# A change to a kernel

A Trainium2 kernel in raw Bass. Each change is traced through the code before it is run; then its result is given, and at the end why.

## The inputs

From the reference program:

~~~python
kernel_name = 'mk_adaln_d2_jaxref_r8_11a483'
~~~

The reference program's inputs, by name, type and shape:

~~~text
L0_attn_inputs: float32 [8, 1024, 128]
L0_attn_Wq: float32 [128, 32]
L0_attn_Wk: float32 [128, 32]
L0_attn_Wvdown: float32 [128, 32]
L0_attn_Wvup: float32 [32, 128]
L0_ffn_Wg: float32 [128, 128]
L0_ffn_bg: float32 [128]
L0_ffn_We: float32 [8, 128, 128]
L0_ffn_be: float32 [8, 128]
L0_c: float32 [8, 128]
L0_wmod: float32 [128, 768]
L1_attn_Wq: float32 [128, 128]
L1_attn_Wk: float32 [128, 128]
L1_attn_Wv: float32 [128, 128]
L1_attn_Wout: float32 [128, 128]
L1_attn_bout: float32 [128]
L1_ffn_W1: float32 [8, 512, 128]
L1_ffn_b1: float32 [8, 512]
L1_ffn_W2: float32 [8, 128, 512]
L1_ffn_b2: float32 [8, 128]
L1_c: float32 [8, 128]
L1_wmod: float32 [128, 768]
~~~

## The kernel

This version passes the check below. Parts that the changes do not touch are left out, as marked.

~~~python
import numpy as np
import concourse.bass as bass
import concourse.mybir as mybir
F32 = mybir.dt.float32
BF16 = mybir.dt.bfloat16
U32 = mybir.dt.uint32
ALU = mybir.AluOpType
ACT = mybir.ActivationFunctionType
AX = mybir.AxisListType
P = 128
B, N, C = 8, 1024, 128
T = N // P
D0 = 32
EXPERTS = 8
HEADS, DH = 16, 8
INTER = 512
KC = INTER // P
BANK = 512
HALVES = N // BANK
EPS = 1e-5
NEG = float(np.finfo(np.float32).min)
PARTS = 3
# ... lines 23 to 28 stand in the diff
GROUP = 2
GROUPS = HEADS // 2 // GROUP
SLOTS = 3
VW = DH + 1
# ... lines 33 to 37 left out
def chunks(i):
    return [(c, min(BANK, (i + 1) * P - c)) for c in range(0, (i + 1) * P, BANK)]
def blocks(i):
# ... lines 41 to 49 stand in the diff
        if 1 <= n < T + 1:
            out += [(1, ("softmax", n - 1))]
# ... lines 52 to 58 left out
def half_line(half):
    first = 4 * half
    out = [(0, ("stats", 1, half, 0)), (1, ("stats", 1, half, 1)), (1, ("apply", 1, half)), (3, ("channels", 1, half)),
           (2, ("wg", half)), (1, ("top", half, 0)), (1, ("top", half, 1)), (1, ("index", half, 0)), (1, ("index", half, 1)),
           (0, ("gating", half, 0)), (1, ("onehot", half)), (0, ("gating", half, 1)), (1, ("onehotT", half)), (1, ("over_gating", half)),
           (0, ("masks_out", half)), (3, ("masks_load", half)), (6, ("hm", first)), (1, ("hm", first + 1)), (1, ("moe_a", first))]
    for t in range(first, first + 4):
        out += [(1, ("moe_a", t))] if t > first else []
# ... lines 67 to 73 stand in the diff
             (2, ("wout_mm", 0)), (1, ("wout_mm", 1)), (1, ("stats_b", 0, 0)), (1, ("stats_b", 0, 1)), (1, ("stats_b", 1, 0)),
             (0, ("apply_b", 0)), (1, ("stats_b", 1, 1)), (1, ("apply_b", 1)), (1, ("x_wff",)), (1, ("channels_b", 0)), (1, ("ffn", 0)),
             (1, ("channels_b", 1)), (1, ("ffn", 1))]
NM_LINE = [(0, ("maxima",)), (1, ("nm_split",)), (5, ("nm",))]
# ... lines 78 to 83 stand in the diff
FRONT_FROM, WEIGHTS_FROM, BACK_FROM, LOAD_BEFORE = -2 * LEAD - 64, 90, 4, 11
WORK = {"gates": 5, "channels": 6, "g0": 9, "v0": 11, "scores": 8, "transpose_p": 6, "wg": 11, "onehotT": 4, "moe_a": 11,
        "moe": 10, "qk1": 11, "v1": 11, "nm": 1, "w2T": 6, "wff_a": 10, "wff": 12, "wout_mm": 11, "channels_b": 6, "ffn": 11}
# ... lines 87 to 98 left out
        self.at, self.start, self.behind = 0, start, behind
# ... lines 100 to 111 left out
        if held is None and all(line.done() for line in until):
# ... lines 113 to 151 left out
        self.bank, self.filled, self.by, self.emptied, self.before = bank, filled, by, emptied, before
def side_table(first, plan, last):
    table, held, counts, filled = {}, {}, {"act": 0, "dve": 0}, 0
    steps = [s for at in sorted(plan) for s in plan[at]]
    for stages, banks in ((first, 2 * BUFFERS + 1), (steps, 1), (last, 2 * BUFFERS + 1)):
        n = 0
        for stage in stages:
            by = EMPTIED_BY.get(stage[0])
            if by:
                counts[by] += 1
                filled += 1
                bank = n % banks
# ... lines 164 to 176 left out
class Engine:
    def __init__(self, e, own):
        self.e, self.own, self.count, self.waited = e, own, 0, {}
    def wait_ge(self, sem, value):
        if value > self.waited.get(sem.name, 0):
            self.waited[sem.name] = value
            self.e.wait_ge(sem, value)
    def tally(self, instruction):
        instruction.then_inc(self.own, 1)
        self.count += 1
# ... lines 187 to 196 stand in the diff
w12_in wout x_bias sums_in numer_in recip over_sums_out over_sums_in numer stats_b small_b xn_b x_wff out0 out1""".split()
def build(nc, ctx, x_in, Wq0, Wk0, Wvdown, Wvup, Wg, bg, We, be, c0, wmod0,
          Wq1, Wk1, Wv1, Wout, bout, W1, b1, W2, b2, c1, wmod1, consts, select, out):
    S = {name: ctx.enter_context(nc.semaphore(name)) for name in SEMAPHORES}
    first, plan, last = make_plan()
    side, before_steps = side_table(first, plan, last)
# ... lines 203 to 206 left out
    side_psum = ctx.enter_context(nc.psum_tensor("side_psum", [P, BANK], F32))
    buffers = [ctx.enter_context(nc.psum_tensor(f"buffer{i}", [P, 2, BANK], F32)) for i in range(BUFFERS)]
    psum = [side_psum[:, :], *(t[:, h, :] for t in buffers for h in range(2))]
    const_sb = sb("consts", [P, 2 * P + EXPERTS])
    ident, tril, iota8 = const_sb[:, 0:P], const_sb[:, P:2 * P], const_sb[:, 2 * P:]
    ident_bf = sb("ident_bf", [P, P], BF16)
    minus_half = sb("minus_half", [P, T])
    wqk0, a0 = sb("wqk0", [C, 2, D0]), sb("a0", [C, C])
    wv0 = sb("wv0", [C, C])
    wg, we = sb("wg", [C, C]), sb("we", [C, EXPERTS, C])
    bg_rows, bout_rows = sb("bg_rows", [P, C]), sb("bout_rows", [P, C])
    be3 = sb("be3", [PARTS * EXPERTS, C], BF16)
    wT1 = sb("wT1", [P, 4, P])
    b1_nat, b1T, b2_sb = sb("b1_nat", [B * KC, P]), sb("b1T", [P, B * KC]), sb("b2_sb", [B, C])
    cT = sb("cT", [C, 2, B])
    modT = sb("modT", [C, 2, 4, B])
    gate_sb = sb("gate_sb", [B, 4, C])
    gates = [sb(f"gates{i}", [P, 4, C]) for i in range(3)]
# ... lines 225 to 229 left out
    wv0b = sb("wv0b", [C, C])
    qk1_parts = [sb("q1_parts", [P, PARTS, N], BF16), sb("k1_parts", [P, PARTS, N], BF16)]
    hT0, g0 = sb("hT0", [C, N]), sb("g0", [C, N])
    rest, q1_rest = sb("rest", [P, N]), sb("q1_rest", [P, N])
    v0 = sb("v0", [P, T, C + 1])
# ... lines 235 to 237 left out
    nm0, rs0 = sb("nm0", [P, T]), sb("rs0", [P, T])
# ... lines 239 to 243 left out
    onehotT = sb("onehotT", [PARTS * EXPERTS, N], BF16)
    masks = sb("masks", [C, EXPERTS, N], BF16)
    hm = [sb(f"hm{i}", [C, EXPERTS, P]) for i in range(2)]
    q_ops = sb("q_ops", [P, SLOTS, GROUP, N], BF16)
    k_ops = sb("k_ops", [P, SLOTS, GROUP, N], BF16)
    v1 = [sb(f"v1_{i}", [P, T, HEADS, VW]) for i in range(2)]
    p_sb = [sb(f"p{i}", [P, 2, BANK]) for i in range(4)]
    mx = [sb(f"row_max{i}", [P, 2, T, HALVES]) for i in range(2)]
    nm, nm_r = sb("nm", [P, 2, T]), sb("nm_r", [P, 2, T])
# ... lines 253 to 263 left out
    wmod = [t[:, 0:6 * C].rearrange("p (j c) -> p j c", c=C) for t in (numer, over_sums)]
    w_nat = w1_sb
    gate_s = w2_sb[0:B, :].rearrange("p (j c) -> p j c", c=C)
    c_sb, c_e = (hT_b[0:B, i * 2 * C:(i + 1) * 2 * C].rearrange("p (l c) -> p l c", c=C) for i in range(2))
    wvd, wvu, wvdT = hT_b[:, 512:512 + D0], hT_b[0:D0, 640:640 + C], hT_b[0:D0, 768:768 + C]
    wqkT = xn_b[0:D0, 0:2, :]
    be_f, be_r = o_sb[0:EXPERTS, 0:C], o_sb[0:EXPERTS, C:2 * C]
# ... lines 271 to 277 stand in the diff
    def batch_row(b):
        return ident[0:B, b:b + 1].broadcast_to([B, P])
    def rows(tile):
        return tile.unsqueeze(1).broadcast_to([P, T, C])
    def two(half, part):
        return range(4 * half + 2 * part, 4 * half + 2 * part + 2)
    def halves(half):
        return slice(4 * half, 4 * half + 4), slice(half * BANK, (half + 1) * BANK)
# ... lines 286 to 292 stand in the diff
        return (S[f"{name}{half}"], 2 * b + which) if which else (S[f"{name}_attn{half}"], b + 1)
    def unit(kind, n):
        at = unit_at[kind, n]
        before = unit_order[at - BUFFERS] if at >= BUFFERS else None
# ... lines 297 to 302 stand in the diff
        e, pe = nc.tensor, Engine(nc.tensor, S["pe_own"])
        def empty(key):
            u = side[key]
            if u.before:
                pe.wait_ge(S["side_" + u.before.by], u.before.emptied)
            return psum[u.bank]
        def emptied(*key):
            u = side[key]
            pe.wait_ge(S["side_" + u.by], u.emptied)
        def four(v, weight, moving):
# ... lines 313 to 356 stand in the diff
                m = e.transpose(v[:, j * P:(j + 1) * P], xn[:, 4 * half + j, :], ident)
            m.then_inc(S["side_filled"], 1)
        def channels(b, which, half):
            v = empty(("channels", b, which, half))
            pe.wait_ge(*norm("xn", b, which, half))
# ... lines 362 to 371 stand in the diff
        def scores(b, i, c):
            v = empty(("scores", b, i, c))
            at, w = chunks(i)[c]
            emptied("channels", b, 0, c)
            emptied("g0", b, i // 4)
            e.matmul(v[:, 0:w], g0[:, i * P:(i + 1) * P], hT0[:, at:at + w], start=True, stop=True).then_inc(S["side_filled"], 1)
        def transpose_p(b, i, c):
            v = empty(("transpose_p", b, i, c))
            pe.wait_ge(S["p0"], b * T + i + 1)
# ... lines 381 to 383 left out
        def times_v_a(b, i):
# ... lines 385 to 388 left out
            pe.wait_ge(S["later"], b + 1)
# ... lines 390 to 404 left out
        def onehotT_stage(b, half):
# ... lines 406 to 419 left out
        def moe(b, t):
# ... lines 421 to 424 left out
        def qk1(b, w, half):
# ... lines 426 to 428 left out
        def v1_stage(b, half):
# ... lines 430 to 475 left out
        def max_scores(n):
            pair, i, half = n // (2 * T), n // 2 % T, n % 2
            slot, of = pair // GROUP % SLOTS, pair % GROUP
# ... lines 479 to 484 left out
        def exp_scores(n):
            pair, kb, half = n // (2 * T), n // 2 % T, n % 2
            slot, of = pair // GROUP % SLOTS, pair % GROUP
# ... lines 488 to 493 left out
        def values(step):
# ... lines 495 to 502 left out
            for hh in range(2):
                for half in range(HALVES):
                    q = 32 * (2 * hh + half)
                    m = e.matmul(pv_psum[q:q + VW, :], v1[b % 2][:, kb, 2 * hp + hh, :], p_sb[(2 * step + half) % 4][:, hh, :],
# ... lines 507 to 512 stand in the diff
            if bank:
                pe.wait_ge(S["side_" + u.by], u.emptied)
# ... lines 515 to 527 left out
    def scalar_program():
        e, act = nc.scalar, Engine(nc.scalar, S["act_own"])
        def filled(*key):
            act.wait_ge(S["side_filled"], side[key].filled)
            return psum[side[key].bank]
        def four(v):
            return v.rearrange("p (t c) -> p t c", c=C)
# ... lines 535 to 554 stand in the diff
                act.wait_ge(S["side_dve"], side["wff", b - 3].emptied)
                for half in range(HALVES):
                    act.wait_ge(S[f"x2_{half}"], b - 2)
# ... lines 558 to 564 stand in the diff
                act.wait_ge(S["side_filled"], side["v1", b - 1, half].filled)
            if which == 2:
                act.wait_ge(S["hm"], b * T + 4 * half + 4)
            block, j = divmod(which, 2)
            hT = hT_f if which else hT0
            e.activation(hT[:, halves(half)[1]], v, ACT.Identity, scale=modT[:, block, 2 * j + 1, b:b + 1],
                         bias=modT[:, block, 2 * j, b:b + 1]).then_inc(S["side_act"], 1)
        def g0_stage(b, half):
# ... lines 573 to 575 left out
            e.copy(g0[:, halves(half)[1]], v).then_inc(S["side_act"], 1)
        def v0_stage(b, half):
# ... lines 578 to 580 left out
            e.copy(v0[:, halves(half)[0], 0:C], four(v)).then_inc(S["side_act"], 1)
        def scores(b, i, c):
# ... lines 583 to 587 left out
            e.copy(s0[i % 2][:, P + at:P + at + w], v[:, 0:w]).then_inc(S["side_act"], 1)
        def exp0(b, i):
            s, n = s0[i % 2], (i + 1) * P
            start = P if i == T - 1 else 0
            act.wait_ge(S["nm0"], b * T + i + 1)
            e.activation(s[:, start:P + n], s[:, start:P + n], ACT.Exp, bias=nm0[:, i:i + 1]).then_inc(S["p0"], 1)
        def transpose_p(b, i, c):
# ... lines 595 to 598 left out
            e.copy(p0T[i % 2][:, some[0]:some[-1] + 1, :].rearrange("p k q -> p (k q)"), v[:, 0:len(some) * P]).then_inc(S["side_act"], 1)
        def gating(b, half, part):
            act.wait_ge(S[f"index{half}"], 2 * b + part + 1)
# ... lines 602 to 606 left out
        def onehotT_stage(b, half):
            v, cols = filled("onehotT", b, half), halves(half)[1]
            if b:
                act.wait_ge(S["side_filled"], side["moe", b - 1, 4 * half + 3].filled)
                act.wait_ge(S[f"masks_out{half}"], 16 * b)
            e.copy(onehotT[:, cols], v.bitcast(BF16)[0:PARTS * EXPERTS, 0:BANK]).then_inc(S["side_act"], 1)
        def moe(b, t):
            v = filled("moe", b, t)
            act.wait_ge(S[f"gp{t // 4}"], b + 1)
            act.wait_ge(S[f"gexp{t // 4}"], b + 1)
# ... lines 617 to 629 stand in the diff
            e.copy(v1[b % 2][:, halves(half)[0], :, 0:DH], v.rearrange("p (t h d) -> p t h d", t=4, d=DH)).then_inc(S["side_act"], 1)
        def nm_stage(pair):
# ... lines 632 to 634 left out
            e.copy(nm_rows[pair % 2][:, :], v).then_inc(S["side_act"], 1)
        def w2T_stage(b):
# ... lines 637 to 639 left out
            e.copy(w2T[:, :, :].rearrange("p k c -> p (k c)"), v).then_inc(S["side_act"], 1)
        def channels_b(b, half):
            v = filled("channels_b", b, half)
            act.wait_ge(S["wv0"], 1)
            if b:
# ... lines 645 to 651 stand in the diff
            act.wait_ge(S["pv_done"], step - 1)
            act.wait_ge(S["exp_filled"], n + 1)
            e.activation(p_sb[n % 4][:, :, :], unit("exp", n)[0][:, :, :], ACT.Exp).then_inc(S["exp_done"], 1)
        def copy_values(pair):
            act.wait_ge(S["pv_done"], T * (pair + 1))
            act.wait_ge(S["attention_out"], 64 * pair)
# ... lines 658 to 665 stand in the diff
            if h > 1 and h % UNITS == 1:
                copy_values(h // UNITS - 1)
# ... lines 668 to 673 left out
    def vector_program():
        e, dve = nc.vector, Engine(nc.vector, S["dve_own"])
        def after(instruction):
            dve.wait_ge(dve.own, dve.tally(instruction))
# ... lines 678 to 683 left out
        e.memset(v0[:, :, C:C + 1], 1.0).then_inc(S["v0_ones"], 1)
# ... lines 685 to 698 left out
        def stats(b, which, half, part):
            if which == 0:
                dve.wait_ge(*loaded(b))
            if which == 1:
                dve.wait_ge(S["side_dve"], side["times_v", b, 4 * half + 2 * part + 1].emptied)
# ... lines 704 to 714 left out
        for half, part in ((0, 0), (0, 1), (1, 0), (1, 1)):
            stats(0, 0, half, part)
        dve.wait_ge(S["c_exp"], 1)
        after(e.tensor_scalar(c_e[:, :, :], c_e[:, :, :], 1.0, None, ALU.add))
        after(e.reciprocal(c_e[:, :, :], c_e[:, :, :]))
# ... lines 720 to 758 stand in the diff
        def times_v(b, i):
            o, x = filled("times_v", b, i), xs[b % 4]
            after(e.reciprocal(rs0[:, i:i + 1], o[:, C:C + 1]))
            e.scalar_tensor_tensor(x[:, i, :], o[:, 0:C], rs0[:, i:i + 1], x[:, i, :], ALU.mult, ALU.add).then_inc(S["side_dve"], 1)
        def wg_stage(b, half):
            v = filled("wg", b, half)
            dve.wait_ge(S["side_filled"], side["channels", b, 1, half].filled)
            e.tensor_tensor(xn_f[:, halves(half)[0], :], four(v), bg_rows[:, :].unsqueeze(1).broadcast_to([P, 4, C]), op=ALU.add).then_inc(S["side_dve"], 1)
        def top(b, half, part):
            dve.wait_ge(S["side_dve"], side["wg", b, half].emptied)
# ... lines 769 to 771 left out
        def index(b, half, part):
            dve.wait_ge(S[f"top{half}"], 2 * b + part + 1)
# ... lines 774 to 776 left out
        def onehot_stage(b, half):
# ... lines 778 to 781 left out
            if b:
                dve.wait_ge(S["side_filled"], side["onehotT", b - 1, half].filled)
# ... lines 784 to 804 left out
        def numerators(b, half):
# ... lines 806 to 809 left out
            cols = halves(half)[1]
# ... lines 811 to 823 left out
        def ffn(b, half):
            v, x, tiles = filled("ffn", b, half), xs[b % 4], halves(half)[0]
            dve.wait_ge(S["x_wff"], b + 1)
            e.tensor_tensor(x[:, tiles, :], four(v), x[:, tiles, :], op=ALU.add).then_inc(S["side_dve"], 1)
# ... lines 828 to 847 left out
    def gpsimd_program():
# ... lines 849 to 858 stand in the diff
            after(e.tensor_scalar(sm[:, 1, tiles], mv[:, tiles, 1], 1.0, EPS, ALU.mult, ALU.add))
            e.tensor_tensor(sm[:, 2, tiles], sm[:, 1, tiles], minus_half[:, tiles], op=ALU.pow).then_inc(signal, 1)
        def norm_apply(src, xn, sm, half, small, signal):
# ... lines 862 to 866 left out
        def stats(b, which, half, part):
# ... lines 868 to 870 left out
            pool.wait_ge(*norm("stats", b, which, half))
            pool.wait_ge(*(norm("xn", b, 1, half) if which == 2 else norm("xn", b - 1, 2 * which, half)))
            mv, sm = (mv_f, sm_f) if which else (mv_attn, sm_attn)
            norm_small(mv, sm, half, norm("small", b, which, half)[0])
        def apply(b, which, half):
            if b == 0:
                return
# ... lines 878 to 884 stand in the diff
            norm_apply(xs[b % 4], xn, sm, half, norm("small", b, which, half), norm("xn", b, which, half)[0])
        stats(0, 0, 0, 1)
        stats(0, 0, 1, 1)
        def gates_stage(b):
            pool.wait_ge(S["side_act"], side["gates", b].emptied)
            pool.wait_ge(S["wv0"], 1)
# ... lines 891 to 904 stand in the diff
            if b:
                pool.wait_ge(S["side_filled"], side["times_v", b - 1, T - 1].filled)
            after(e.tensor_scalar(v0_later[:, T - 2, :], v0[:, T - 1, :], 1.0, 0.0, ALU.mult, ALU.add))
# ... lines 908 to 911 left out
            m.then_inc(S["later"], 1)
        def scores(b, i, c):
            s, n = s0[i % 2], (i + 1) * P
            if c == 0 and i < T - 1:
                before = (b, i - 2) if i >= 2 else (b - 1, i + T - 2)
                if before[0] >= 0:
                    pool.wait_ge(S["side_filled"], side["transpose_p", *before, len(blocks(before[1])) - 1].filled)
# ... lines 919 to 925 stand in the diff
            if not part:
                return
            tiles = halves(half)[0]
            pool.wait_ge(S[f"top{half}"], 2 * b + 2)
            e.tensor_scalar(ngmx[:, tiles], top8[:, tiles, 0], -1.0, 0.0, ALU.mult, ALU.add).then_inc(S[f"ngmx{half}"], 1)
        def hm_stage(b, t):
            pool.wait_ge(S["side_act"], side["channels", b, 1, t // 4].emptied)
            pool.wait_ge(S[f"masks_in{t // 4}"], 16 * (b + 1))
            if (b, t) >= (0, 2):
                before = (b, t - 2) if t >= 2 else (b - 1, t + T - 2)
                if before[0] >= 0:
                    pool.wait_ge(S["side_filled"], side["moe", *before].filled)
            cols = slice(t * P, (t + 1) * P)
            e.tensor_tensor(hm[t % 2][:, :, :], masks[:, :, cols], hT_f[:, cols].unsqueeze(1).broadcast_to([C, EXPERTS, P]),
                            op=ALU.mult).then_inc(S["hm"], 1)
        def residual(b, q):
            tiles, x = halves(q)[0], xs[b % 4]
            pool.wait_ge(S["side_act"], side["moe", b, 4 * q + 3].emptied)
            after(e.tensor_tensor(xn_f[:, tiles, :], xn_f[:, tiles, :], gates[b % 3][:, 1, :].unsqueeze(1).broadcast_to([P, 4, C]), op=ALU.mult))
            e.tensor_tensor(x[:, tiles, :], x[:, tiles, :], xn_f[:, tiles, :], op=ALU.add).then_inc(S[f"x2_{q}"], 1)
# ... lines 946 to 953 left out
        def wout_stage(b):
            gate = gates[b % 3]
# ... lines 956 to 967 left out
        def numerators(b, half):
# ... lines 969 to 972 left out
            cols = halves(half)[1]
# ... lines 974 to 986 left out
        def x_wff(b):
            x = xs[b % 4]
            pool.wait_ge(S["side_dve"], side["wff", b].emptied)
            pool.wait_ge(S["xn_b"], 2 * b + 2)
            e.tensor_tensor(x[:, :, :], x[:, :, :], rows(wff[:, 1, :]), op=ALU.add).then_inc(S["x_wff"], 1)
# ... lines 992 to 1004 left out
    def sync_program():
        e, sp = nc.sync, Engine(nc.sync, None)
        def load_x(b):
            if b >= 4:
                sp.wait_ge(S[f"out{b % 2}"], 32 * ((b - 4) // 2 + 1))
            e.dma_start(xs[b % 4][:, :, :], x_in[b].rearrange("(t p) c -> p t c", p=P)).then_inc(S[f"in_x{b % 4}"], 16)
        load_x(0)
        for dst, src in ((c_sb[:, 0, :], c0), (c_sb[:, 1, :], c1), (const_sb[:, :], consts)):
# ... lines 1013 to 1022 stand in the diff
                         (b1_nat[:, :], b1.rearrange("g (k o) -> (g k) o", o=P)), (b2_sb[:, :], b2)):
            e.dma_start(dst, src).then_inc(S["in_rest"], 16)
        load_x(1)
# ... lines 1026 to 1038 stand in the diff
            sp.wait_ge(S[f"masks_in{half}"], 16 * b)
            e.dma_start(masks_dram[:, cols], onehotT[0:EXPERTS, cols]).then_inc(S[f"masks_out{half}"], 16)
        def masks_load(b, half):
            cols = halves(half)[1]
            sp.wait_ge(S[f"masks_out{half}"], 16 * (b + 1))
            if b:
# ... lines 1045 to 1059 stand in the diff
            for hh in range(2):
                at = ROW_HALF * hh + K_MAX
                dst = q_ops[at:at + PARTS, slot, of, :].rearrange("r (i q) -> r i q", q=P)
                e.dma_start(dst, nm_rows[buf][PARTS * T * hh:PARTS * T * (hh + 1), :]).then_inc(S[f"maxima{buf}"], 16)
        def values_out(pair):
            b, hp = divmod(pair, HEADS // 2)
            sp.wait_ge(S["pv_copied"], pair + 1)
            if b >= 2:
                sp.wait_ge(S["numer_in"], 16 * (b - 1))
                sp.wait_ge(S["sums_in"], 16 * (b - 1))
            for hh in range(2):
                for half in range(HALVES):
                    q = 32 * (2 * hh + half)
                    e.dma_start(attention_dram[b % 2, 2 * hp + hh, :, halves(half)[1]], o_sb[q:q + VW, :]).then_inc(S["attention_out"], 16)
        def load_w12(b):
            if b:
                sp.wait_ge(S["side_filled"], side["wff", b - 1].filled)
            sp.wait_ge(S["wT1"], 1)
            sp.wait_ge(S["gate"], 1)
            e.dma_start(w1_sb[:, :, :], W1[b].rearrange("(k o) c -> o k c", o=P)).then_inc(S["w12_in"], 16)
            e.dma_start(w2_sb[:, :], W2[b]).then_inc(S["w12_in"], 16)
        def sums_load(b):
            sp.wait_ge(S["attention_out"], 64 * (b + 1) * HEADS // 2)
# ... lines 1083 to 1096 left out
        def ffn(b, half):
            tiles = halves(half)[0]
            sp.wait_ge(S["side_dve"], side["ffn", b, half].emptied)
# ... lines 1100 to 1119 left out
        for name, *at in last:
            if name in stages:
# ... lines 1122 to 1128 stand in the diff
    gpsimd_program()
    sync_program()
# ... lines 1131 to 1148 left out
~~~

## The check

Each version is built for the chip and then run in the instruction-level simulator with its race detector on. The run must end, and the outputs must be finite and agree with the reference within bounds. A version can fail by a data race, a semaphore race, a deadlock, NaN or inf, wrong values, a read of memory that it has not written, or a refusal by the build. The simulator fills memory that was never written with NaN and refuses most reads of bytes that still belong to an earlier tile.

## Change 1, to the kernel above

~~~diff
--- before.py
+++ after.py
@@ -23,6 +23,8 @@
 Q_PART = (0, 0, 0, 1, 1, 2)
 K_PART = (0, 1, 2, 0, 1, 0)
 PRODUCTS = len(Q_PART)
+PART_RUNS = (((0, 3, 0), (3, 5, 1), (5, 6, 2)), ((0, 3, 0), (3, 5, 0), (5, 6, 0)))
+STORES = 2 * len(PART_RUNS[0])
 K_MAX = PRODUCTS * 8
 K_EXP = K_MAX + PARTS
 ROW_HALF = 64
@@ -41,9 +43,9 @@
     some = list(range(1 if i == T - 1 else 0, i + 2))
     return [some[c:c + 4] for c in range(0, len(some), 4)]
 def front_line():
-    out = [(0, ("gates",)), (0, ("stats", 0, 0, 0)), (1, ("stats", 0, 0, 1)), (1, ("stats", 0, 1, 0)), (1, ("stats", 0, 1, 1)),
+    out = [(0, ("stats", 0, 0, 0)), (1, ("stats", 0, 0, 1)), (1, ("stats", 0, 1, 0)), (1, ("stats", 0, 1, 1)),
            (0, ("apply", 0, 0)), (2, ("apply", 0, 1)), (1, ("channels", 0, 0)), (1, ("g0", 0)), (1, ("channels", 0, 1)),
-           (1, ("g0", 1)), (1, ("v0", 0)), (1, ("v0", 1)), (0, ("later",))]
+           (1, ("g0", 1)), (1, ("gates",)), (1, ("v0", 0)), (1, ("v0", 1)), (0, ("later",))]
     for n in range(T + 3):
         if 2 <= n < T + 2:
             out += [(1, ("transpose_p", n - 2, c)) for c in range(len(blocks(n - 2)))]
@@ -67,7 +69,7 @@
         out += [(1, ("moe", t))] + ([(0, ("hm", t + 2))] if t < first + 2 else [])
     out += [(1, ("residual", half)), (2, ("stats", 2, half, 0)), (1, ("stats", 2, half, 1)), (1, ("apply", 2, half)), (3, ("channels", 2, half))]
     for w in range(2):
-        out += [(2 - w, ("qk1", w, half))] + ([(0, ("parts", w))] if half else [])
+        out += [(2 - w, ("qk1", w, half)), (0, ("parts", w, half))]
     return out + [(1, ("v1", half))]
 WEIGHTS_LINE = [(0, ("load_w12",)), (5, ("wout",)), (0, ("w2T",)), (2, ("wff_a",)), (1, ("wff",)), (1, ("x_bias",))]
 BACK_LINE = [(0, ("sums_load",)), (5, ("sums",)), (2, ("sums_out",)), (3, ("sums_in",)), (5, ("numerators", 0)), (1, ("numerators", 1)),
@@ -78,6 +80,7 @@
 EMPTIED_BY = {"gates": "act", "channels": "act", "g0": "act", "v0": "act", "scores": "act", "transpose_p": "act",
               "times_v": "dve", "wg": "dve", "onehotT": "act", "moe": "act", "qk1": "act", "v1": "act",
               "w2T": "act", "wff": "dve", "wout_mm": "dve", "channels_b": "act", "ffn": "dve", "nm": "act"}
+ZERO_TEST_ON_DVE = 2
 ON_DVE = {"stats", "softmax", "times_v", "wg", "top", "index", "onehot", "over_gating", "wff", "wout_mm", "stats_b", "ffn", "maxima"}
 ON_ACT = {"exp0", "gating"} | {name for name, by in EMPTIED_BY.items() if by == "act"} - {"nm"}
 SPLIT_FROM = 4
@@ -187,10 +190,10 @@
         return self.count
 SEMAPHORES = """pe_own act_own dve_own pool_own
 in_c in_first in_rest in_x0 in_x1 in_x2 in_x3 be3_in
-c_exp c_silu c_transposed cT mod_mm mod gate_mm gate wvd_transposed wvdT wv0_mm wv0 wqk_transposed wqkT a0_mm a0 w_transposed wT1 b1_transposed b1T
+c_exp c_silu c_transposed cT mod_mm0 mod_mm1 mod gate_mm gate w0_transposed wvdT wv0_mm wv0 wqkT a0_mm a0 w_transposed wT1 b1_transposed b1T
 half_ready v0_ones v1_ones pv_zero be_split operands_set ident_bf
 side_filled side_act side_dve
-wv0b stats0 stats1 small0 small1 xn0 xn1 stats_attn0 stats_attn1 small_attn0 small_attn1 xn_attn0 xn_attn1 split later masked nm0 p0 top0 top1 ngmx0 ngmx1 index0 index1 onehot0 onehot1
+wv0b stats0 stats1 small0 small1 xn0 xn1 stats_attn0 stats_attn1 small_attn0 small_attn1 xn_attn0 xn_attn1 split0_0 split0_1 split1_0 split1_1 later masked nm0 p0 top0 top1 ngmx0 ngmx1 index0 index1 onehot0 onehot1
 masks_out0 masks_out1 masks_in0 masks_in1 hm gexp0 gexp1 gp0 gp1 x2_0 x2_1 parts0 parts1
 max_filled max_done exp_filled exp_done pv_done pv_copied attention_out operands0 operands1 operands2
 nm nm_split maxima0 maxima1
@@ -271,7 +274,7 @@
     be_parts = o_sb[0:EXPERTS, 2 * C:2 * C + PARTS * C // 2].bitcast(BF16).rearrange("p (r c) -> p r c", c=C)
     wff = sb("wff", [C, 2, C])
     woutb, boutb = sb("woutb", [C, C]), sb("boutb", [P, C])
-    products_dram = nc.dram_tensor("products", [2, 2, HEADS, PRODUCTS, DH, N], BF16, kind="Internal").ap()
+    products_dram = nc.dram_tensor("products", [2, 2, PRODUCTS, HEADS * DH, N], BF16, kind="Internal").ap()
     masks_dram = nc.dram_tensor("masks_rows", [EXPERTS, N], BF16, kind="Internal").ap()
     attention_dram = nc.dram_tensor("attention", [2, HEADS, VW, N], F32, kind="Internal").ap()
     over_sums_dram = nc.dram_tensor("over_sums_rows", [HEADS, N], F32, kind="Internal").ap()
@@ -286,7 +289,7 @@
     def loaded(b):
         return S[f"in_x{b % 4}"], 16 * (b // 4 + 1)
     def operands(g):
-        return S[f"operands{g % SLOTS}"], 4 * 16 * (g // SLOTS + 1)
+        return S[f"operands{g % SLOTS}"], 4 * GROUP * 16 * (g // SLOTS + 1)
     def maxima_in(pair):
         return S[f"maxima{pair % 2}"], 2 * 16 * (pair // 2 + 1)
     def norm(name, b, which, half):
@@ -297,6 +300,19 @@
         return buffers[at % BUFFERS], before
     def qk1_rest(w):
         return xn_f[:, :, :].rearrange("p t c -> p (t c)") if w else q1_rest
+    def store_parts(queue, b, w, half):
+        cols = halves(half)[1]
+        for r0, r1, part in PART_RUNS[w]:
+            src = qk1_parts[w][:, part:part + r1 - r0, cols] if w else qk1_parts[w][:, part:part + 1, cols].broadcast_to([P, r1 - r0, BANK])
+            dst = products_dram[b % 2, w, r0:r1, :, cols].rearrange("r p n -> p r n")
+            queue.dma_start(dst, src).then_inc(S[f"parts{w}"], 16)
+    def fetch_operands(queue, g, w):
+        b, slot, p0 = g // GROUPS, g % SLOTS, (g % GROUPS) * GROUP
+        for of in range(GROUP):
+            for hh in range(2):
+                head = DH * (2 * (p0 + of) + hh)
+                queue.dma_start((q_ops, k_ops)[w][rows_of(hh, K_MAX), slot, of, :],
+                                products_dram[b % 2, w, :, head:head + DH, :]).then_inc(S[f"operands{slot}"], 16)
     def rows_of(hh, count):
         return slice(ROW_HALF * hh, ROW_HALF * hh + count)
     def tensor_program():
@@ -313,44 +329,43 @@
             for j in range(4):
                 m = e.matmul(v[:, j * C:(j + 1) * C], weight(j), moving, start=True, stop=True)
             m.then_inc(S["side_filled"], 1)
+        def modulations(l, bank):
+            for j, six in enumerate((0, 1, 3, 4)):
+                m = e.matmul(bank[:, j * B:(j + 1) * B], wmod[l][:, six, :], cT[:, l, :], start=True, stop=True)
+            m.then_inc(S[f"mod_mm{l}"], 1)
         pe.wait_ge(S["c_silu"], 1)
         pe.wait_ge(S["in_c"], 48)
         for j in range(2):
-            m = e.transpose(psum[0][:, j * B:(j + 1) * B], c_e[:, j, :], ident[0:B, 0:B])
+            m = e.transpose(psum[6][:, j * B:(j + 1) * B], c_e[:, j, :], ident[0:B, 0:B])
         m.then_inc(S["c_transposed"], 1)
         pe.wait_ge(S["cT"], 1)
-        pe.wait_ge(S["in_first"], 64)
-        mod_view = psum[1][:, 0:2 * 4 * B].rearrange("p (l j b) -> p l j b", l=2, j=4)
-        for l in range(2):
-            for j, six in enumerate((0, 1, 3, 4)):
-                m = e.matmul(mod_view[:, l, j, :], wmod[l][:, six, :], cT[:, l, :], start=True, stop=True)
-        m.then_inc(S["mod_mm"], 1)
-        gate_view = psum[2][0:B, :].rearrange("p (j c) -> p j c", c=C)
-        for l in range(2):
-            for j, six in enumerate((2, 5)):
-                m = e.matmul(gate_view[:, 2 * l + j, :], cT[:, l, :], wmod[l][:, six, :], start=True, stop=True)
-        m.then_inc(S["gate_mm"], 1)
-        e.transpose(psum[3][0:D0, 0:C], wvd[:, :], ident).then_inc(S["wvd_transposed"], 1)
-        pe.wait_ge(S["wvdT"], 1)
-        e.matmul(psum[4][:, 0:C], wvdT[:, :], wvu[:, :], start=True, stop=True).then_inc(S["wv0_mm"], 1)
-        pe.wait_ge(S["in_rest"], 13 * 16)
-        for j in range(2):
-            m = e.transpose(psum[3][0:D0, j * C:(j + 1) * C], wqk0[:, j, :], ident)
-        m.then_inc(S["wqk_transposed"], 1)
-        for j in range(4):
-            m = e.transpose(psum[5][:, j * P:(j + 1) * P], w_nat[:, j, :], ident)
-        m.then_inc(S["w_transposed"], 1)
-        e.transpose(psum[6][:, 0:B * KC], b1_nat[:, :], ident[0:B * KC, 0:B * KC]).then_inc(S["b1_transposed"], 1)
-        pe.wait_ge(S["wqkT"], 1)
-        pe.wait_ge(S["wv0"], 1)
-        e.matmul(psum[4][:, 0:C], wqkT[:, 0, :], wqkT[:, 1, :], start=True, stop=True).then_inc(S["a0_mm"], 1)
-        pe.wait_ge(S["mod"], 1)
-        pe.wait_ge(S["gate"], 1)
-        pe.wait_ge(S["wT1"], 1)
-        pe.wait_ge(S["b1T"], 1)
-        pe.wait_ge(S["a0"], 1)
+        pe.wait_ge(S["in_first"], 96)
+        modulations(0, psum[5])
+        def weights():
+            for j in range(2):
+                e.transpose(psum[6][0:D0, j * C:(j + 1) * C], wqk0[:, j, :], ident)
+            e.transpose(psum[6][0:D0, 2 * C:3 * C], wvd[:, :], ident).then_inc(S["w0_transposed"], 1)
+            gate_view = psum[4][0:B, :].rearrange("p (j c) -> p j c", c=C)
+            for l in range(2):
+                for j, six in enumerate((2, 5)):
+                    m = e.matmul(gate_view[:, 2 * l + j, :], cT[:, l, :], wmod[l][:, six, :], start=True, stop=True)
+            m.then_inc(S["gate_mm"], 1)
+            pe.wait_ge(S["wqkT"], 1)
+            e.matmul(psum[2][:, 0:C], wqkT[:, 0, :], wqkT[:, 1, :], start=True, stop=True).then_inc(S["a0_mm"], 1)
+            pe.wait_ge(S["wvdT"], 1)
+            e.matmul(psum[3][:, 0:C], wvdT[:, :], wvu[:, :], start=True, stop=True).then_inc(S["wv0_mm"], 1)
+            pe.wait_ge(S["in_rest"], 11 * 16)
+            for j in range(4):
+                m = e.transpose(psum[6][:, j * P:(j + 1) * P], w_nat[:, j, :], ident)
+            m.then_inc(S["w_transposed"], 1)
+            pe.wait_ge(S["a0"], 1)
+            e.transpose(psum[2][:, 0:B * KC], b1_nat[:, :], ident[0:B * KC, 0:B * KC]).then_inc(S["b1_transposed"], 1)
+            pe.wait_ge(S["wv0"], 1)
+            modulations(1, psum[3])
+            pe.wait_ge(S["b1T"], 1)
         def gates_stage(b):
             v = empty(("gates", b))
+            pe.wait_ge(S["gate"], 1)
             e.matmul(v, batch_row(b), gate_sb[:, :, :].rearrange("p j c -> p (j c)"), start=True, stop=True).then_inc(S["side_filled"], 1)
         def transposes(v, xn, half):
             for j in range(4):
@@ -362,10 +377,13 @@
             transposes(v, xn_f if which else xn_attn, half)
         def g0_stage(b, half):
             v = empty(("g0", b, half))
+            pe.wait_ge(S["mod"], 1 + half)
             emptied("channels", b, 0, half)
             e.matmul(v, a0[:, :], hT0[:, halves(half)[1]], start=True, stop=True).then_inc(S["side_filled"], 1)
         def v0_stage(b, half):
             v = empty(("v0", b, half))
+            pe.wait_ge(S["mod"], 2)
+            pe.wait_ge(S["wT1"], 1)
             emptied("channels", b, 0, half)
             pe.wait_ge(S["wv0b"], b + 1)
             four(v, lambda j: hT0[:, (4 * half + j) * P:(4 * half + j + 1) * P], wv0b[:, :])
@@ -507,6 +525,8 @@
                                  start=kb == 0, stop=kb == T - 1)
             m.then_inc(S["pv_done"], 1)
         for name, *at in first:
+            if (name, *at) == ("g0", 0, 0):
+                weights()
             if name in stages:
                 stages[name](*at)
         for bank, u in before_steps.items():
@@ -535,20 +555,20 @@
         act.wait_ge(S["in_c"], 48)
         e.activation(c_e[:, :, :], c_sb[:, :, :], ACT.Exp, scale=-1.0).then_inc(S["c_exp"], 1)
         act.wait_ge(S["c_transposed"], 1)
-        e.copy(cT[:, :, :], psum[0][:, 0:2 * B].rearrange("p (l b) -> p l b", b=B)).then_inc(S["cT"], 1)
-        act.wait_ge(S["wvd_transposed"], 1)
-        e.copy(wvdT[:, :], psum[3][0:D0, 0:C]).then_inc(S["wvdT"], 1)
-        act.wait_ge(S["wv0_mm"], 1)
-        e.copy(wv0[:, :], psum[4][:, 0:C]).then_inc(S["wv0"], 1)
-        act.wait_ge(S["wqk_transposed"], 1)
-        e.copy(wqkT[:, :, :], psum[3][0:D0, 0:2 * C].rearrange("p (j c) -> p j c", c=C)).then_inc(S["wqkT"], 1)
-        act.wait_ge(S["w_transposed"], 1)
-        e.mul(wT1[:, 0:2, :], psum[5][:, 0:2 * P].rearrange("p (j h) -> p j h", h=P), DH ** -0.25)
-        e.copy(wT1[:, 2:4, :], psum[5][:, 2 * P:].rearrange("p (j h) -> p j h", h=P)).then_inc(S["wT1"], 1)
-        act.wait_ge(S["b1_transposed"], 1)
-        e.copy(b1T[:, :], psum[6][:, 0:B * KC]).then_inc(S["b1T"], 1)
-        act.wait_ge(S["a0_mm"], 1)
-        e.mul(a0[:, :], psum[4][:, 0:C], D0 ** -0.5).then_inc(S["a0"], 1)
+        e.copy(cT[:, :, :], psum[6][:, 0:2 * B].rearrange("p (l b) -> p l b", b=B)).then_inc(S["cT"], 1)
+        def weights():
+            act.wait_ge(S["w0_transposed"], 1)
+            e.copy(wqkT[:, :, :], psum[6][0:D0, 0:2 * C].rearrange("p (j c) -> p j c", c=C)).then_inc(S["wqkT"], 1)
+            e.copy(wvdT[:, :], psum[6][0:D0, 2 * C:3 * C]).then_inc(S["wvdT"], 1)
+            act.wait_ge(S["a0_mm"], 1)
+            e.mul(a0[:, :], psum[2][:, 0:C], D0 ** -0.5).then_inc(S["a0"], 1)
+            act.wait_ge(S["wv0_mm"], 1)
+            e.copy(wv0[:, :], psum[3][:, 0:C]).then_inc(S["wv0"], 1)
+            act.wait_ge(S["b1_transposed"], 1)
+            e.copy(b1T[:, :], psum[2][:, 0:B * KC]).then_inc(S["b1T"], 1)
+            act.wait_ge(S["w_transposed"], 1)
+            e.mul(wT1[:, 0:2, :], psum[6][:, 0:2 * P].rearrange("p (j h) -> p j h", h=P), DH ** -0.25)
+            e.copy(wT1[:, 2:4, :], psum[6][:, 2 * P:].rearrange("p (j h) -> p j h", h=P)).then_inc(S["wT1"], 1)
         def gates_stage(b):
             v = filled("gates", b)
             if b >= 3:
@@ -558,7 +578,7 @@
             e.copy(gates[b % 3][:, :, :].rearrange("p j c -> p (j c)"), v).then_inc(S["side_act"], 1)
         def channels(b, which, half):
             v = filled("channels", b, which, half)
-            act.wait_ge(S["mod"], 1)
+            act.wait_ge(S["mod"], 1 + which // 2)
             if which == 0 and b:
                 act.wait_ge(S["side_filled"], side["scores", b - 1, T - 1, 1].filled)
             if which == 1 and b:
@@ -617,13 +637,17 @@
             e.activation(xn_f[:, t, :], v[:, 0:C], ACT.Relu, scale=gp[:, t:t + 1]).then_inc(S["side_act"], 1)
         def qk1(b, w, half):
             v, cols = filled("qk1", b, w, half), halves(half)[1]
-            act.wait_ge(S[f"parts{w}"], 16 * PRODUCTS * b)
+            act.wait_ge(S[f"parts{w}"], 16 * STORES * b)
             e.copy(qk1_parts[w][:, 0, cols], v)
             if w:
                 act.wait_ge(S["side_filled"], side["channels", b, 2, half].filled)
             else:
-                act.wait_ge(S["split"], 2 * b - 1)
+                act.wait_ge(S[f"split0_{half}"], b)
             e.copy(qk1_rest(w)[:, cols], v).then_inc(S["side_act"], 1)
+        def parts(b, w, half):
+            if (b, w) == (0, 1):
+                act.wait_ge(S[f"split1_{half}"], 1)
+                store_parts(e, b, w, half)
         def v1_stage(b, half):
             v = filled("v1", b, half)
             act.wait_ge(S["pv_done"], (b - 1) * PERIOD)
@@ -645,7 +669,7 @@
                 act.wait_ge(S["side_filled"], side["ffn", b - 1, 1].filled)
             e.activation(hT_b[:, halves(half)[1]], v, ACT.Identity, scale=modT[:, 1, 3, b:b + 1], bias=modT[:, 1, 2, b:b + 1]).then_inc(S["side_act"], 1)
         stages = {"gates": gates_stage, "channels": channels, "g0": g0_stage, "v0": v0_stage, "scores": scores, "exp0": exp0,
-                  "transpose_p": transpose_p, "gating": gating, "onehotT": onehotT_stage, "moe": moe, "qk1": qk1, "v1": v1_stage,
+                  "transpose_p": transpose_p, "gating": gating, "onehotT": onehotT_stage, "moe": moe, "qk1": qk1, "parts": parts, "v1": v1_stage,
                   "nm": nm_stage, "w2T": w2T_stage, "channels_b": channels_b}
         def exps(n):
             step = n // 2
@@ -658,8 +682,13 @@
             act.wait_ge(S["be3_in"], PARTS * 16)
             e.copy(o_sb[:, :], pv_psum[:, :]).then_inc(S["pv_copied"], 1)
         for name, *at in first:
+            if (name, *at) == ("g0", 0, 0):
+                weights()
             if name in stages:
                 stages[name](*at)
+        act.wait_ge(S["operands_set"], 2)
+        act.wait_ge(S["parts1"], 16 * STORES)
+        fetch_operands(e, 0, 1)
         for h in range(-2 * LEAD, PAIRS * UNITS + 2):
             if 0 <= h < PAIRS * UNITS:
                 exps(h)
@@ -720,39 +749,45 @@
         e.tensor_tensor(c_e[:, :, :], c_e[:, :, :], c_sb[:, :, :], op=ALU.mult).then_inc(S["c_silu"], 1)
         apply(0, 0, 0)
         apply(0, 0, 1)
+        def modulations(l, bank):
+            dve.wait_ge(S[f"mod_mm{l}"], 1)
+            view = bank[:, 0:4 * B].rearrange("p (j b) -> p j b", j=4)
+            e.tensor_copy(modT[:, l, 0::2, :], view[:, 0::2, :])
+            e.tensor_scalar(modT[:, l, 1::2, :], view[:, 1::2, :], 1.0, None, ALU.add).then_inc(S["mod"], 1)
+        modulations(0, psum[5])
         e.tensor_copy(ident_bf[:, :], ident).then_inc(S["ident_bf"], 1)
-        dve.wait_ge(S["mod_mm"], 1)
-        mod_view = psum[1][:, 0:2 * 4 * B].rearrange("p (l j b) -> p l j b", l=2, j=4)
-        e.tensor_copy(modT[:, :, 0::2, :], mod_view[:, :, 0::2, :])
-        e.tensor_scalar(modT[:, :, 1::2, :], mod_view[:, :, 1::2, :], 1.0, None, ALU.add).then_inc(S["mod"], 1)
         dve.wait_ge(S["gate_mm"], 1)
-        gate_view = psum[2][0:B, :].rearrange("p (j c) -> p j c", c=C)
+        gate_view = psum[4][0:B, :].rearrange("p (j c) -> p j c", c=C)
         flat, sign2 = gate_sb[:, :, :].rearrange("p j c -> p (j c)"), gate_s.rearrange("p j c -> p (j c)")
         e.tensor_scalar(gate_s, gate_view, 0.0, 2.0, ALU.is_ge, ALU.mult)
         after(e.tensor_copy(gate_sb[:, :, :], gate_view))
         after(e.scalar_tensor_tensor(flat, sign2, -1.0, flat, ALU.add, ALU.mult))
         after(e.tensor_scalar(flat, flat, 0.25, None, ALU.max))
         e.scalar_tensor_tensor(flat, sign2, -1.0, flat, ALU.add, ALU.mult).then_inc(S["gate"], 1)
+        modulations(1, psum[3])
         e.memset(pv_psum[:, :], 0.0).then_inc(S["pv_zero"], 1)
         for v in v1:
             e.memset(v[:, :, :, DH:VW], 1.0).then_inc(S["v1_ones"], 1)
-        dve.wait_ge(S["in_rest"], 13 * 16)
+        dve.wait_ge(S["in_rest"], 11 * 16)
         after(e.tensor_copy(be_parts[:, 0, :], be_f[:, :]))
         after(e.tensor_tensor(be_r[:, :], be_f[:, :], be_parts[:, 0, :], op=ALU.subtract))
         after(e.tensor_copy(be_parts[:, 1, :], be_r[:, :]))
         e.tensor_tensor(be_parts[:, 2, :], be_r[:, :], be_parts[:, 1, :], op=ALU.subtract).then_inc(S["be_split"], 1)
-        def split(parts, r, rows_):
-            after(e.tensor_tensor(r[0:rows_, :], r[0:rows_, :], parts[0:rows_, 0, :], op=ALU.subtract))
-            after(e.tensor_scalar(parts[0:rows_, 1, :], r[0:rows_, :], 1.0, 0.0, ALU.mult, ALU.add))
-            e.tensor_tensor(parts[0:rows_, 2, :], r[0:rows_, :], parts[0:rows_, 1, :], op=ALU.subtract).then_inc(S["split"], 1)
-        def parts(b, w):
+        for hh in range(2):
+            e.memset(k_ops[ROW_HALF * hh + 32:ROW_HALF * (hh + 1), :, :, :], 1.0).then_inc(S["operands_set"], 1)
+        def parts(b, w, half):
             if b:
                 return
-            dve.wait_ge(S["side_act"], side["qk1", b, w, 1].emptied)
-            split(qk1_parts[w], qk1_rest(w), P)
+            dve.wait_ge(S["side_act"], side["qk1", b, w, half].emptied)
+            p, r = qk1_parts[w][:, :, halves(half)[1]], qk1_rest(w)[:, halves(half)[1]]
+            after(e.tensor_tensor(r, r, p[:, 0, :], op=ALU.subtract))
+            after(e.tensor_copy(p[:, 1, :], r))
+            e.tensor_tensor(p[:, 2, :], r, p[:, 1, :], op=ALU.subtract).then_inc(S[f"split{w}_{half}"], 1)
         def softmax(b, i):
             s, n = s0[i % 2], (i + 1) * P
             dve.wait_ge(S["masked"], b * T + i + 1)
+            if b < ZERO_TEST_ON_DVE:
+                after(e.tensor_scalar(rest[:, 0:n], s[:, P:P + n], 0.0, NEG, ALU.is_equal, ALU.mult))
             after(e.tensor_tensor_reduce(out=s[:, P:P + n], in0=s[:, P:P + n], in1=rest[:, 0:n], scale=1.0, scalar=NEG,
                                          op0=ALU.add, op1=ALU.max, accum_out=mx0[:, i:i + 1]))
             e.tensor_scalar(nm0[:, i:i + 1], mx0[:, i:i + 1], -1.0, None, ALU.mult).then_inc(S["nm0"], 1)
@@ -849,10 +884,6 @@
         e, pool = nc.gpsimd, Engine(nc.gpsimd, S["pool_own"])
         def after(instruction):
             pool.wait_ge(pool.own, pool.tally(instruction))
-        for hh in range(2):
-            after(e.memset(k_ops[ROW_HALF * hh + 32:ROW_HALF * (hh + 1), :, :, :], 1.0))
-        e.memset(nm_r[:, :, :], 0.0).then_inc(S["operands_set"], 1)
-        pool.wait_ge(S["operands_set"], 1)
         def norm_small(mv, sm, half, signal):
             tiles = halves(half)[0]
             e.tensor_scalar(sm[:, 0, tiles], mv[:, tiles, 0], -1.0, 0.0, ALU.mult, ALU.add)
@@ -878,7 +909,7 @@
             if which == 0:
                 pool.wait_ge(S["side_filled"], side["channels", b - 1, 0, half].filled)
             if which == 1:
-                pool.wait_ge(S["split"], 2 * b)
+                pool.wait_ge(S[f"split1_{half}"], b)
             if which == 2:
                 pool.wait_ge(S[f"x2_{half}"], b + 1)
             xn, sm = (xn_f, sm_f) if which else (xn_attn, sm_attn)
@@ -891,14 +922,14 @@
             if b:
                 pool.wait_ge(S["side_filled"], side["v0", b - 1, 1].filled)
             e.tensor_tensor(wv0b[:, :], wv0[:, :], gates[b % 3][:, 0, :], op=ALU.mult).then_inc(S["wv0b"], 1)
-        def split(parts, r, rows_):
-            after(e.tensor_tensor(r[0:rows_, :], r[0:rows_, :], parts[0:rows_, 0, :], op=ALU.subtract))
-            after(e.tensor_scalar(parts[0:rows_, 1, :], r[0:rows_, :], 1.0, 0.0, ALU.mult, ALU.add))
-            e.tensor_tensor(parts[0:rows_, 2, :], r[0:rows_, :], parts[0:rows_, 1, :], op=ALU.subtract).then_inc(S["split"], 1)
-        def parts(b, w):
-            if b:
-                pool.wait_ge(S["side_act"], side["qk1", b, w, 1].emptied)
-                split(qk1_parts[w], qk1_rest(w), P)
+        def parts(b, w, half):
+            if b == 0:
+                return
+            pool.wait_ge(S["side_act"], side["qk1", b, w, half].emptied)
+            p, r = qk1_parts[w][:, :, halves(half)[1]], qk1_rest(w)[:, halves(half)[1]]
+            after(e.tensor_tensor(r, r, p[:, 0, :], op=ALU.subtract))
+            after(e.tensor_scalar(p[:, 1, :], r, 1.0, 0.0, ALU.mult, ALU.add))
+            e.tensor_tensor(p[:, 2, :], r, p[:, 1, :], op=ALU.subtract).then_inc(S[f"split{w}_{half}"], 1)
         def later(b):
             pool.wait_ge(S["side_act"], side["v0", b, 1].emptied)
             pool.wait_ge(S["v0_ones"], 1)
@@ -919,7 +950,11 @@
                 e.memset(s[:, 0:P], NEG)
             if c == len(chunks(i)) - 1:
                 pool.wait_ge(S["side_act"], side["scores", b, i, c].emptied)
-                after(e.tensor_tensor(s[:, n:n + P], s[:, n:n + P], tril, op=ALU.mult))
+                m = e.tensor_tensor(s[:, n:n + P], s[:, n:n + P], tril, op=ALU.mult)
+                if b < ZERO_TEST_ON_DVE:
+                    m.then_inc(S["masked"], 1)
+                    return
+                after(m)
                 pool.wait_ge(S["nm0"], b * T + i)
                 e.tensor_scalar(rest[:, 0:n], s[:, P:P + n], 0.0, NEG, ALU.is_equal, ALU.mult).then_inc(S["masked"], 1)
         def top(b, half, part):
@@ -1013,10 +1048,9 @@
             e.dma_start(dst, src).then_inc(S["in_c"], 16)
         for dst, src in ((wmod[0][:, :, :], wmod0.rearrange("k (j c) -> k j c", c=C)),
                          (wmod[1][:, :, :], wmod1.rearrange("k (j c) -> k j c", c=C)),
-                         (wvd[:, :], Wvdown), (wvu[:, :], Wvup)):
+                         (wvd[:, :], Wvdown), (wvu[:, :], Wvup), (wqk0[:, 0, :], Wq0), (wqk0[:, 1, :], Wk0)):
             e.dma_start(dst, src).then_inc(S["in_first"], 16)
-        for dst, src in ((wqk0[:, 0, :], Wq0), (wqk0[:, 1, :], Wk0),
-                         (wg[:, :], Wg), (bg_rows[:, :], bg.partition_broadcast(P)),
+        for dst, src in ((wg[:, :], Wg), (bg_rows[:, :], bg.partition_broadcast(P)),
                          (we[:, :, :], We.rearrange("e c f -> c e f")), (be_f[:, :], be),
                          (w_nat[:, 0, :], Wq1), (w_nat[:, 1, :], Wk1), (w_nat[:, 2, :], Wv1), (w_nat[:, 3, :], Wout),
                          (bout_rows[:, :], bout.partition_broadcast(P)),
@@ -1026,13 +1060,14 @@
         sp.wait_ge(S["be_split"], 1)
         for j in range(PARTS):
             e.dma_start(be3[j * EXPERTS:(j + 1) * EXPERTS, :], be_parts[:, j, :]).then_inc(S["be3_in"], 16)
-        def parts(b, w):
-            sp.wait_ge(S["split"], 2 * b + w + 1)
+        def parts(b, w, half):
+            if (b, w) == (0, 1):
+                return
+            sp.wait_ge(S[f"split{w}_{half}"], b + 1)
             if b >= 2:
                 for g in range((b - 1) * GROUPS - GROUPS, (b - 1) * GROUPS):
                     sp.wait_ge(*operands(g))
-            for r, part in enumerate((Q_PART, K_PART)[w]):
-                e.dma_start(products_dram[b % 2, w, :, r, :, :], qk1_parts[w][:, part, :]).then_inc(S[f"parts{w}"], 16)
+            store_parts(e, b, w, half)
         def masks_out(b, half):
             cols = halves(half)[1]
             sp.wait_ge(S["side_act"], side["onehotT", b, half].emptied)
@@ -1045,15 +1080,12 @@
                 sp.wait_ge(S["hm"], (b - 1) * T + 4 * half + 4)
             e.dma_start(masks[:, :, cols], masks_dram[:, cols].unsqueeze(0).broadcast_to([C, EXPERTS, BANK])).then_inc(S[f"masks_in{half}"], 16)
         def load_operands(g):
-            b, slot, p0 = g // GROUPS, g % SLOTS, (g % GROUPS) * GROUP
-            sp.wait_ge(S["operands_set"], 1)
+            sp.wait_ge(S["operands_set"], 2)
             if g >= SLOTS:
                 sp.wait_ge(S["exp_filled"], 2 * T * GROUP * (g - SLOTS + 1))
-            for w, ops in enumerate((q_ops, k_ops)):
-                sp.wait_ge(S[f"parts{w}"], 16 * PRODUCTS * (b + 1))
-                for hh in range(2):
-                    src = products_dram[b % 2, w].rearrange("(p k) r d n -> k (r d) p n", k=2)[hh, :, p0:p0 + GROUP, :]
-                    e.dma_start(ops[rows_of(hh, K_MAX), slot, :, :], src).then_inc(S[f"operands{slot}"], 16)
+            for w in range(2 if g else 1):
+                sp.wait_ge(S[f"parts{w}"], 16 * STORES * (g // GROUPS + 1))
+                fetch_operands(e, g, w)
         def nm_stage(pair):
             buf, slot, of = pair % 2, pair // GROUP % SLOTS, pair % GROUP
             sp.wait_ge(S["side_act"], side["nm", pair].emptied)
@@ -1122,7 +1154,7 @@
                 stages[name](*at)
         for half in range(2):
             sp.wait_ge(S[f"out{half}"], 32 * (B // 2))
-            sp.wait_ge(S[f"parts{half}"], 16 * PRODUCTS * B)
+            sp.wait_ge(S[f"parts{half}"], 16 * STORES * B)
     tensor_program()
     scalar_program()
     vector_program()
~~~

### Trace

1. The diff, hunk by hunk.
 - `PART_RUNS`, `STORES = 6` are new.
 - `front_line`: `gates` moves after `g0` half 1. `parts` becomes per half.
 - `ZERO_TEST_ON_DVE = 2`. Semaphores: `mod_mm0/1`, `w0_transposed`, `split{w}_{half}` are new; `mod_mm`, `wvd_transposed`, `wqk_transposed`, `split` go.
 - `products_dram` becomes [2, 2, 6, 128, N]. `operands(g)` counts 4·GROUP·16 = 128 per use.
 - `store_parts` and `fetch_operands` are new.
 - PE, ACT and DVE preambles are reordered over banks psum[2..6], with a `weights()` block before `g0(0,0)`.
 - ACT issues the first K store and the first K fetch. The zero test of batches 0 and 1 moves to DVE. The `k_ops` memsets move to DVE; the `nm_r` memset goes.
 - `in_first` 96, `in_rest` 11·16. SP `parts` and `load_operands` change.

2. Input counts. `in_first`: wmod0, wmod1, wvd, wvu, wqk0 twice = 6 transfers = 96, which matches. `in_rest` was 13 with two wqk0 loads, so 11 now: wg, bg, we, be, four w_nat, bout, b1, b2 = 11. Full totals are awaited, so no partial count misleads. This closes.

3. Product layout. For w=0, `PART_RUNS[0]` gives r 0-2 part 0, r 3-4 part 1, r 5 part 2, matching `Q_PART`, by broadcast. The slice `[:, part:part+1, cols]` broadcast to [P, r1-r0, 512] is a source repeat, which is allowed. For w=1: r 0-2 parts 0,1,2; r 3-4 parts 0,1; r 5 part 0, matching `K_PART`. Destination "r p n -> p r n" gives [128, r, 512], in DRAM, with partition first on the SBUF side. Six stores per (b, w): 3 runs × 2 halves = `STORES`. This closes.

4. Fetch. Rows h·8+d, head = 8·(2·(p0+of)+hh). The source [6, 8, 1024] has 48 rows and the destination [48, 1024]. Shapes differ in rank, yet the old source with `(r d) p n` was [48, 2, 1024]. As to whether `dma_start` accepts 3-D against 2-D: `nm_stage` already sends a [24, q] source into a 3-D destination [3, 8, 128], and there the destination is in SBUF with a dim 0 of 3. So differing ranks of equal element count are accepted there, and likely here. Order: source (r, d, n) against rows r·8+d, correct. Transfers per group: 2 of × 2 hh × 2 w = 8 = 128 increments, matching `operands`.

5. PE preamble banks. psum[6] receives the c transposes, then ACT copies to `cT`. PE waits `cT`, then `modulations(0, psum[5])`. Then come `stats`, `channels(0,0,0)` in `first`, up to `g0`. In `side_table`, `first` uses `banks = 2*BUFFERS+1`, seven if BUFFERS is 3: side bank, three buffers of two banks, plus pv is 1+6+1 = 8. Filled units in `first` order: channels(0,0) → bank 0, channels(0,1) or g0(0) → bank 1.
 The front line order is channels 0, g0 0, channels 1, g0 1, gates, v0 0, v0 1. How `first` is composed is left out; if it follows the line, banks are 0, 1, 2, 3, 4, 5, 6, then 0 for the next.

6. Does anything still use those banks? `weights()` runs before g0(0,0) and uses 6, 4, 2, 3, 5. channels(0,0,1) uses bank 2. PE's last write to psum[2] is the b1 transpose; `pe.wait_ge(S["b1T"], 1)` at the end of `weights` covers ACT's read. g0 half 1 fills bank 3, where `modulations(1, psum[3])` is read by DVE. g0 waits `mod >= 1 + half` = 2, which DVE raises after the second read. That wait stands after `empty` and before the matmul. gates fills bank 4: it waits `gate`, raised after DVE copied `gate_view`. v0 half 0 fills bank 5: `mod` 2. v0 half 1 fills bank 6: waits `wT1`, raised after ACT read psum[6]. The custom waits match exactly this bank assignment, which supports the order in 5.

7. `mod` with half-steps. DVE's two instructions in `modulations`: copy, then tensor_scalar carrying the increment. In-order engine completion covers both; the former code had the same pair, and the increment sits on the later instruction of a strict FIFO. `modulations(0)` emits `mod`=1, the second 2. `act` channels waits 1 + which//2: which 0 and 1 use block 0, which 2 uses block 1 = layer 1. `block, j = divmod(which, 2)` agrees. `channels_b` reads modT block 1, but waits `wv0`; act has long passed mod 2 by then.

8. Bank collisions inside `weights`. PE writes psum[6] columns for wqk and wvd, after `cT` was awaited. Gate goes to psum[4]. a0 to psum[2] after `wqkT`, wv0 to psum[3] after `wvdT`. Does w_nat's overwrite of psum[6] follow both ACT reads? `wvdT` is raised after `wqkT` on ACT. b1 into psum[2] waits `a0`; modulations(1) into psum[3] waits `wv0`. All close.
 Deadlock: ACT order is wqkT, wvdT, a0, wv0, b1T, wT1; PE sends w_transposed before b1_transposed without needing wT1. ACT enters `weights` after channels(0,0,0), which PE issued before. DVE waits mod_mm0, gate_mm, mod_mm1, all from PE. mod_mm1 needs wv0 and in_rest. No cycle.

9. Storage aliasing. `wmod` lies in `numer`, `over_sums`; `w_nat = w1_sb`, `gate_s` = w2_sb. `load_w12` waits `wT1` and `gate`. wqkT is in xn_b, wvd in hT_b; their late writers come with the back line. wmod[1] is read until modulations(1); `numer` and `over_sums` are written much later, after attention. c_sb and wvd share hT_b in distinct columns. wqkT is `xn_b[0:D0, 0:2, :]`; stats_b and apply_b are far later.

10. `after` ordering with `nm_r`. The memset `nm_r` = 0.0 is removed. Is it ever partly read before written? nm and nm_r are [P, 2, T]; the split writer lies in left-out DVE or Pool lines. If maxima write nm and nm_split writes the whole of nm_r, nothing is missed; the printed lines do not decide. A waiter for `operands_set` beyond SP may sit in left-out lines at value 1; with two DVE increments in order a value-1 wait remains well defined.

11. `k_ops` memset on DVE: partitions 32-63 and 96-127. Rows 32-47 are later overwritten by fetches; fetch waits `operands_set >= 2` on both SP and ACT. K_EXP rows 48-50 keep 1.0. Start partitions 32 and 96 are legal with 32 rows.

12. Split and reuse. ACT qk1 for w=0 waits `split0_{half} >= b`, reading the previous split of `rest` q1_rest; w=1 waits channels(b,2) filled. Pool `apply` which 1 waits `split1_{half} >= b` before overwriting xn_f. ACT qk1 also waits `parts{w} >= 96·b`, all six stores done. In batch b the first half's store adds 48 only for b+1 later, after its own qk1, and qk1 half 1 of batch b follows `parts(b,0,0)` stores: 96b is already met by then, or was awaited for half 0. Could half 0's wait at 96b be met early? Batch b's stores need batch b's split, so no.

13. Two queues for `parts1`: ACT issues (0,1), SP issues b ≥ 1. ACT waits `parts1 >= 96` before its first fetch; SP waits 96 in group 1. SP's b=1 stores on `parts1` need ACT's qk1(1,1), which needs `parts1 >= 96`. Ordered.
 `operands0`: ACT adds 64, SP adds 64; waits are at 128 multiples. SP's group 3 waits `exp_filled`, which implies group 0 consumed. Closed.

14. Does ACT reach the K store without deadlock? `parts` is in `stages` for ACT; in `plan` rounds (0,1) is absent, being in `first`. ACT waits split1_half from DVE, whose `parts` follows in line. Race: ACT qk1 w=1 half 1 writes other columns. Fine.

15. Zero test on DVE for b < 2. `rest` is written by DVE and read by DVE after its own wait. Pool: `masked` now rises on the tril multiply. DVE's softmax waits `masked >= b·8+i+1`; s columns P..P+n contain the tril block s[n:n+P]; earlier columns are ACT copies. Does `masked` imply these? Pool waited `side_act` for the last chunk, in order. The removed Pool `nm0` wait guards `rest` only; at b=2, i=0 Pool waits nm0 ≥ 16, DVE's last read. NEG·1 and 0·NEG = -0: finite. For c=0 the memset s[:,0:P] precedes the tril multiply on Pool; for i=0 both fall in the same call, and exp0 reads s[:,0:P]. Previously `after(m)` drained the own semaphore; now the increment sits on the later instruction. Separate columns, and the later completion covers cross-core work, since each core runs in order. ACT exp0 through nm0 is covered.

16. The riskiest access is the reuse of psum[2..6] by `first` stages, closed by `mod`, `gate`, `wT1` and `b1T`. The in-between `stats` and `apply` stages do not touch PSUM. The remaining risk lies in the removed `nm_r` memset and left-out waits on changed names. The forecast is a pass.

Verdict before the run: it passes the check (chance of passing: 77 in 100).

### Result

The version passed the check. It also gave the right result on a Trainium2 chip.

## Why change 1 passed

A near version failed with a data race:

~~~text
PsumBankConflict: PSUM bank conflict (core 0): Activation READ(buffer2) and the earlier PE WRITE(buffer2) both use PSUM bank 7, partitions 0-31, and nothing orders them: the earlier instruction is PE instruction #13 and engine Activation is only synchronized with PE instructions through #12.
Prior Instruction I-66 :  PE Matmult out=[dt.float32@buffer2_set+768:[[1024, 32], [1, 128]]] in=[dt.float32@consts_set:[[264, 128], [1, 128]], dt.float32@hT_b_set+512:[[1024, 128], [1, 32]]] start_tensor_calc=True stop_tensor_calc=True is_transpose=True tile_size=(128, 32) tile_position=(0, 0)  update:S[wvd_transposed]++1
[cut]
~~~

From that version to this one (the hunks that bear on the fault; 6 others are left out):

~~~diff
--- before.py
+++ after.py
@@ -191,5 +191,5 @@
 SEMAPHORES = """pe_own act_own dve_own pool_own
 in_c in_first in_rest in_x0 in_x1 in_x2 in_x3 be3_in
-c_exp c_silu c_transposed cT mod_mm0 mod_mm1 mod gate_mm gate wvd_transposed wvdT wv0_mm wv0 wqk_transposed wqkT a0_mm a0 w_transposed wT1 b1_transposed b1T
+c_exp c_silu c_transposed cT mod_mm0 mod_mm1 mod gate_mm gate w0_transposed wvdT wv0_mm wv0 wqkT a0_mm a0 w_transposed wT1 b1_transposed b1T
 half_ready v0_ones v1_ones pv_zero be_split operands_set ident_bf
 side_filled side_act side_dve
@@ -342,10 +341,9 @@
         pe.wait_ge(S["cT"], 1)
         pe.wait_ge(S["in_first"], 96)
-        modulations(0)
+        modulations(0, psum[5])
         def weights():
             for j in range(2):
-                m = e.transpose(psum[6][0:D0, j * C:(j + 1) * C], wqk0[:, j, :], ident)
-            m.then_inc(S["wqk_transposed"], 1)
-            e.transpose(psum[6][0:D0, 2 * C:3 * C], wvd[:, :], ident).then_inc(S["wvd_transposed"], 1)
+                e.transpose(psum[6][0:D0, j * C:(j + 1) * C], wqk0[:, j, :], ident)
+            e.transpose(psum[6][0:D0, 2 * C:3 * C], wvd[:, :], ident).then_inc(S["w0_transposed"], 1)
             gate_view = psum[4][0:B, :].rearrange("p (j c) -> p j c", c=C)
             for l in range(2):
@@ -559,7 +558,6 @@
         e.copy(cT[:, :, :], psum[6][:, 0:2 * B].rearrange("p (l b) -> p l b", b=B)).then_inc(S["cT"], 1)
         def weights():
-            act.wait_ge(S["wqk_transposed"], 1)
+            act.wait_ge(S["w0_transposed"], 1)
             e.copy(wqkT[:, :, :], psum[6][0:D0, 0:2 * C].rearrange("p (j c) -> p j c", c=C)).then_inc(S["wqkT"], 1)
-            act.wait_ge(S["wvd_transposed"], 1)
             e.copy(wvdT[:, :], psum[6][0:D0, 2 * C:3 * C]).then_inc(S["wvdT"], 1)
             act.wait_ge(S["a0_mm"], 1)
~~~

The easiest place to break was the PE preamble, where several results share a bank. In `weights()`, two `wqk0` transposes and one `wvd` transpose write `psum[6]`. ACT waits once, on `w0_transposed`, which the last of the three increments. PE matmuls complete in program order (Trainium skill, TensorE page), so all three writes are then finished.

The near version put `wqk_transposed` on the second transpose and let ACT start copying `wqkT` at once, while the `wvd` transpose could still be writing columns 256 to 383 of that bank. The message names this pair: PE #13, `update:S[wvd_transposed]++1`, against an ACT read synchronised only through #12. Disjoint columns do not help. The rule, from the message and the skill's PSUM page, is one bank and quadrant, ordered as a whole.

The printed hunks also give `modulations` a bank argument. Which banks the near version used for `modulations(1)` and the `b1_nat` transpose is not printed, so nothing is claimed of them there. In the version that passed, the `b1_nat` transpose enters `psum[2]` after `a0`, and `modulations(1)` enters `psum[3]` after `wv0`. `pe.wait_ge(S["mod"], 1 + half)` keeps `g0` half 1 off `psum[3]` until DVE has read it.

The trace in hindsight. The forecast was right. Steps 6 and 8 decided it: they pair the later bank reuses with `mod`, `gate`, `wT1`, `b1T`, `a0` and `wv0`. Step 8 is incomplete: it orders the writes to `psum[6]` and the overwrite, but never names `w0_transposed`, the line that holds ACT's first read back until the third transpose is done. Step 6 is false in one detail: it lists bank 5 among those that `weights()` uses, but `weights()` on PE uses `psum[6]`, `psum[4]`, `psum[2]` and `psum[3]`, and `psum[5]` is written before it by `modulations(0, psum[5])`. Its conclusion stands, since `mod` at 2 still covers DVE's read of `psum[5]`. Step 5 left the second bank open, and step 6 took the order of `front_line`; the composition of `first` is left out. Steps 4 (operand ranks), 10 (`nm_r`), 14 (the contents of `plan`) and part of 15 (completion across Pool cores) rest on left-out lines or a guess. The pass settles that the build takes the ranks and that the simulator meets no unwritten `nm_r` read. The chip run gave the right result.

To carry over. When transposes or matmuls read by another engine are packed into one PSUM bank and quadrant, check that the reader is ordered after the last PE write made there before the read, even if the columns are disjoint, and that each later PE write there is ordered after the read.
